# A change to a kernel

A Trainium2 kernel in Tile. Each change is traced through the code before it is run; then its result is given, and at the end why.

## The inputs

From the reference program:

~~~python
kernel_name = 'mk_adj_preln_d4_adj_64_060e91'
~~~

The reference program's inputs, by name, type and shape:

~~~text
x: float32 [4096, 64]
adj: float32 [4096, 4096]
L0_gnn_W: float32 [64, 64]
L0_gnn_b: float32 [64]
L0_gnn_scale: float32 []
L0_gnn_Wq: float32 [64, 64]
L0_gnn_bq: float32 [64]
L0_gnn_scale_q: float32 []
L0_gnn_Wk: float32 [64, 64]
L0_gnn_bk: float32 [64]
L0_gnn_scale_k: float32 []
L0_gnn_att_bias: float32 []
L0_gnn_att_scale: float32 []
L1_gnn_weight: float32 [64, 64]
L1_gnn_bias: float32 [64]
L2_gnn_t: float32 [1]
L3_gnn_W: float32 [64, 128]
~~~

## The kernel

This version passes the check below. Parts that the changes do not touch are left out, as marked.

~~~python
import random
from collections import deque
from contextlib import ExitStack
from types import SimpleNamespace
import concourse.bass as bass
import concourse.tile as tile
from concourse import mybir
from concourse.masks import make_identity
from concourse._compat import with_exitstack
F32 = mybir.dt.float32
BF16 = mybir.dt.bfloat16
FP8 = mybir.dt.float8e4
# ... lines 13 to 18 left out
PSUM = bass.MemoryType.PSUM
N = 4096
D = 64
P = 128
NT = N // P
IB = 512
NIB = N // IB
CI = IB // P
CG = 2
NG = NT // CG
# ... lines 29 to 45 left out
):
    nc = tc.nc
    cpool = ctx.enter_context(tc.tile_pool(name="const", bufs=1))
# ... lines 49 to 74 left out
    after = cpool.tile([P, P], BF16, name="after")
# ... lines 76 to 84 left out
    level = cpool.tile([P, 2], F32, name="level")
    for n, unit in enumerate((UNIT, 1.0)):
        nc.vector.memset(level[0:D, n : n + 1], unit * STEP / UP)
        nc.vector.memset(level[D:P, n : n + 1], unit / UP)
    turn_v = cpool.tile([P, 1], F32, name="turn_v")
    odd = cpool.tile([P, NIB * NT], F32, name="odd")
# ... lines 91 to 95 left out
    def model(general):
        sfx = "_g" if general else ""
        stack = ExitStack()
        def pool(name, bufs, on=stack, **kw):
            return on.enter_context(tc.tile_pool(name=name + sfx, bufs=bufs, **kw))
# ... lines 101 to 103 left out
        x_sb = main.tile([P, NT, D], F32, name="x_sb" + sfx)
        fa = main.tile([P, NT, D], F32, name="fa" + sfx)
        rdegs = main.tile([P, NT], F32, name="rdegs" + sfx)
        def rows_in(gr):
            r0, n = ROWS[gr]
            for r in range(r0, r0 + n, HR):
                rows = slice(r, r + HR)
                nc.sync.dma_start(out=x_sb[:, rows, :], in_=x[:, rows, :])
        rows_in(0)
        order0 = tuple(reversed(range(NIB)))
        first_cols = [g for r0, n in ROWS for g in range(r0 // CG, (r0 + n) // CG)]
        todo = [
            (ib, g) for ib in order0 for g in (first_cols if ib == order0[0] else range(NG))
        ]
        masks = {}
        def get_mask(mp, ib):
            masks[ib] = mp.tile([P, NT, IB], FP8, name=f"mask{ib}{sfx}")
        loaded = [0]
        def load_masks(n):
            while n and not general and loaded[0] < len(todo) and todo[loaded[0]][0] in masks:
                ib, g = todo[loaded[0]]
                nc.gpsimd.dma_start(out=masks[ib][:, g * CG : (g + 1) * CG, :], in_=adjt[ib, g])
                loaded[0] += 1
# ... lines 127 to 132 stand in the diff
        ck = None if general else pool("ck", 1)
        pm = pool("pm", 1, space=PSUM)
        mp0 = pool("mask_a", 1, side="right")
        for ib in order0[:EARLY]:
            get_mask(mp0, ib)
        l0 = ExitStack()
        kpool = pool("kpool", 1, l0)
        fb = kpool.tile([P, NT, D], F32, name="fb" + sfx)
        kt = kpool.tile([P, NT // 2, P], F32, name="kt" + sfx)
        def rows_tile(name, tag, on=epi, bufs=1, dtype=F32):
# ... lines 143 to 150 stand in the diff
                nc.vector.tensor_scalar(asb, acc, scale, None, ALU.mult)
            elif isinstance(scale, float):
                nc.scalar.activation(asb, acc, AF.Copy, scale=scale)
            else:
                nc.scalar.activation(asb, acc, AF.Identity, scale=scale)
            return asb
        def turned(asb, b, tag):
            if b is None:
                pt = pm.tile([P, CI, D], F32, tag="pr", name=f"pt{tag}{sfx}")
            else:
                pt = bank(b, f"pt{tag}", (P, CI, D))
            for c in range(CI):
                nc.tensor.matmul(
                    pt[:, c, :], asb[:, c * P : (c + 1) * P], fold, start=True, stop=True
                )
# ... lines 166 to 171 stand in the diff
        def rsqrt(v, tag, on=epi, n=CI, key=""):
            y, a = (small(f"rs_{a}{key}", tag, on, n) for a in "ya")
            nc.vector.tensor_scalar(
                y.bitcast(I32), v.bitcast(I32), -0.5, 1597463007.0, ALU.mult, ALU.add
            )
            for _ in range(3):
                nc.gpsimd.tensor_tensor(a, y, y, ALU.mult)
                nc.gpsimd.tensor_tensor(a, a, v, ALU.mult)
                nc.gpsimd.tensor_scalar(a, a, -0.5, 1.5, ALU.mult, ALU.add)
                nc.gpsimd.tensor_tensor(y, y, a, ALU.mult)
            return y
        def norm(rows, h, tag, table, up=UP):
            xr = x_sb[:, rows, :]
            st = small("st", tag)
            nc.vector.tensor_reduce(st, xr, AX.X, ALU.add)
            nc.vector.tensor_scalar(st, st, -1.0 / D, None, ALU.mult)
            yield
            xc = rows_tile("xc", tag)
            nc.gpsimd.tensor_tensor(xc, xr, bc(st, CI), ALU.add)
            yield
            sq = rows_tile("sq", tag)
            nc.scalar.activation(sq, xc, AF.Square)
            yield
            va = small("va", tag)
            nc.vector.tensor_reduce(va, sq, AX.X, ALU.add)
            if table:
                yield
                rs = small("rs", tag)
                nc.scalar.activation(
                    rs, va, AF.Sqrt, bias=eps if up == 1.0 else eps_up, scale=1.0 / D / up / up
                )
                yield
                nc.vector.reciprocal(rs, rs)
# ... lines 205 to 210 stand in the diff
            yield
        jobs = deque()
        def push(job, lag):
            jobs.append([job, lag])
        def step():
            for job in list(jobs):
                if job[0] is not None and next(job[0], jobs) is jobs:
                    job[0] = None
                job[1] -= 1
                if job[1] > 0:
                    break
            while jobs and jobs[0][0] is None and jobs[0][1] <= 0:
                jobs.popleft()
        ready = {}
        def need(layer, t):
            while t // CI not in ready.setdefault(layer, set()):
                assert jobs
# ... lines 228 to 233 left out
        def load(stream, ib, g, name):
            at = stream.tile([P, CG, IB], F32, tag="at", name=f"{name}_{ib}_{g}{sfx}")
            nc.sync.dma_start(out=at, in_=adjt[ib, g])
            return at
        checks = deque(() if general else range(NIB * NT))
        more = []
        def check(tiles=1):
            if not checks:
                return
            k = checks.popleft()
            ib, t = divmod(k, NT)
            if tiles == 2 and k % 2 == 0:
                checks.popleft()
                at = more[0].tile([P, CG, IB], F32, tag="ckw", name=f"ckw_{k}", bufs=more[1])
                nc.sync.dma_start(out=at, in_=adjt[ib, t // CG])
            else:
                at = ck.tile([P, IB], F32, tag="ck", name=f"ck_{k}", bufs=CHECKED)
                nc.sync.dma_start(out=at, in_=adjt[ib, t // CG][:, t % CG, :])
            nc.vector.scalar_tensor_tensor(
                at, at, 0.0, at, ALU.not_equal, ALU.not_equal, accum_out=odd[:, k : k + 1]
            )
# ... lines 255 to 258 left out
        pp = pool("pp0", 2, l0, space=PSUM)
        ppro = pool("pp_p", 1, pro_stack, space=PSUM)
        if not general:
# ... lines 262 to 264 left out
        if not general:
            more_in()
        brow = pro.tile([P, 3 * D], BF16, name="brow" + sfx)
        ones = pro.tile([P, P], BF16, name="ones" + sfx)
        nc.vector.memset(ones, 1.0)
        def bias_rows():
            v = vec[:, V_B : V_B + 3 * D]
            sel = pro.tile([P, 3], F32, name="sel" + sfx)
            high = pro.tile([P, 3 * D], BF16, name="high" + sfx)
            left, part = (
                pro.tile([P, 3 * D], F32, name=f"brow_{a}{sfx}") for a in ("left", "part")
            )
            total = pro.tile([P, 3 * D], F32, name="brow_sum" + sfx)
# ... lines 278 to 287 left out
        class Listing:
# ... lines 289 to 291 left out
            def add(self, engine, us, emit, *after, takes=(), frees=None, at=0.0):
                part = SimpleNamespace(
                    engine=engine, us=us, emit=emit, after=after, takes=takes, frees=frees, at=at,
                    n=len(self.parts), then=[], place=None,
                )
                for q in after:
                    q.then.append(part)
                self.parts.append(part)
                return part
            def plan(self, names, lead):
                busy, places = {}, dict.fromkeys(names, 0.0)
                at = [part.at for part in self.parts]
# ... lines 304 to 306 left out
                while able:
                    best = None
                    for part in able:
                        t, place = max(at[part.n], busy.get(part.engine, 0.0)), None
                        if part.takes:
                            free = [(places[n], n) for n in part.takes if places[n] is not None]
# ... lines 313 to 327 left out
                    order.append(part)
                    for q in part.then:
                        at[q.n] = max(at[q.n], end + self.HOP)
                        open_[q.n] -= 1
                        if not open_[q.n]:
                            able.append(q)
                assert len(order) == len(self.parts)
                return last, order, where
            def run(self, names):
                draw = random.Random(1)
                lead = [0.0] * len(self.parts)
                best = self.plan(names, lead)
                for _ in range(self.TRIALS):
                    other = list(lead)
                    for _ in range(draw.randint(1, 4)):
                        other[draw.randrange(len(other))] = draw.uniform(-2.0, 2.0)
                    plan = self.plan(names, other)
                    if plan[0] <= best[0]:
                        best, lead = plan, other
                for part in best[1]:
                    part.place = best[2][part.n]
                    part.emit(part)
# ... lines 350 to 359 left out
        TURN = ("pm", "pa")
        def turn_tile(part, name, shape=(P, CI, P)):
            on, tag = (pm, "pr") if part.place == "pm" else (pa0, "pa")
            return on.tile(list(shape), F32, tag=tag, name=name + sfx)
        def before0(todo, gr, bias):
# ... lines 365 to 369 left out
            def add(engine, us, emit, *after, **kw):
                return todo.add(engine, us, emit, *after, **kw)
# ... lines 372 to 375 left out
            def buffer(tag, name, shape):
                return pro.tile(shape, F32, tag=f"{tag}{gr}", name=f"{name}{gr}{sfx}")
# ... lines 378 to 410 left out
            at = (6.6, 14.5)[gr]
            last = None
            for u in HALF:
                last = add("DVE", 0.68, mean(u), *([last] if last else []), at=at + 0.9 * u)
# ... lines 415 to 441 left out
            def across(frm, name, needs, to, waits=()):
                done = []
                for u in HALF:
                    t = add("PE", 1.15, turned_half(frm, u, name), *needs[u], takes=TURN)
                    done.append(add("ACT", 0.6, laid(to, u, name), t, *waits, frees=t))
                return done
            ht = across(lambda u: v.xc[:, of(u), :], "h", [[x] for x in xn], "ht")
            def product(frm, pairs, n, first, start, name):
                w = n * D
                sets = K if n == 1 else HK
                def emit(_):
                    if start:
                        v.ps = ppro.tile([P, CG, IB], F32, tag="ps", name=f"ps_{name}{gr}{sfx}")
                        for s in range(2):
                            half = slice(s * D, (s + 1) * D)
                            nc.tensor.matmul(
                                v.ps[:, s, 0 : sets * w].rearrange("p (k d) -> p k d", d=w), ones[half, :],
# ... lines 459 to 461 left out
                    for k, pair in pairs:
                        for s in range(2):
                            half = slice(s * D, (s + 1) * D)
                            nc.tensor.matmul(
                                v.ps[:, s, k * w : (k + 1) * w], getattr(v, frm)[half, pair, :],
# ... lines 467 to 471 left out
            for u in HALF:
                pairs = [(k, k) for k in range(u * HK, (u + 1) * HK)]
                hs.append(
                    add(
                        "PE", 1.4, product("ht", pairs, 1, W_L, u == 0, "h"), ht[u], *hs, bias,
                        **({"takes": ("ps",)} if u == 0 else {}),
                    )
                )
            def h_out(u):
                def emit(_):
# ... lines 482 to 484 left out
                    nc.scalar.copy(
                        v.t[:, :, k, :], v.ps.rearrange("p s (k d) -> p s k d", d=D)[:, :, k, :]
# ... lines 487 to 539 left out
            def factors(name, frm, buf, n, scales, frm_parts, waits):
# ... lines 541 to 552 left out
                for j in range(n * len(HALF)):
                    sq.append(
                        add("ACT", 0.57, squares(name, frm, buf, n, j), sg, *waits, *sq[-1:])
                    )
                    rr.append(add("DVE", 0.62, norms(name, n, j), sq[-1], *rr[-1:]))
# ... lines 558 to 582 left out
            def q_out(u):
                def emit(_):
                    if u == 0:
                        v.tq = buffer("C", "tq", [P, len(HALF), 2, 2 * HK, D])
                    nc.scalar.copy(v.tq[:, u].rearrange("p s k d -> p s (k d)"), v.ps)
                return emit
            for u in HALF:
                pairs = [(k, u * HK + k) for k in range(HK)]
                qs.append(
                    add(
                        "PE", 1.4, product("hq", pairs, 2, W_QK, True, f"q{u}"), hq[u], *tq,
                        takes=("ps",),
                    )
                )
                tq.append(add("ACT", 1.02, q_out(u), qs[u], frees=qs[u]))
# ... lines 598 to 622 left out
            for u in HALF:
                kr.append(add("DVE", 0.65, qk_rows(u, 1, nc.vector), rq, *kr))
                krw.append(add("ACT", 0.23, qk_times(u, 1), kr[u]))
            for u in reversed(HALF):
                if lead:
                    q = add("DVE", 0.65, qk_rows(u, 0, nc.vector), rq)
                else:
                    q = add("POOL", 1.35, qk_rows(u, 0, nc.gpsimd), rq)
                fq[u] = add("ACT", 0.23, qk_times(u, 0), q)
            ktd = across(lambda u: v.kr[:, of(u), :], "k", [[x] for x in krw], None)
            return hw, fq, ktd
        def count_constants():
            tmp = epi.tile([P, 2, P], F32, tag="sup", name="tri")
            tri, diag = tmp[:, 0, :], tmp[:, 1, :]
            nc.gpsimd.memset(tri, 1.0)
            nc.gpsimd.affine_select(
                out=tri,
                in_=tri,
                compare_op=ALU.is_gt,
                fill=0.0,
                base=0,
                pattern=[[-1, P]],
# ... lines 645 to 650 stand in the diff
            yield
            wn = wxn_sb[:, 1, :]
            size = epi.tile([P, D], F32, tag="sq", name="wn_size")
# ... lines 654 to 659 stand in the diff
            yield
            bound, steps, turn = (small(f"wn_{a}", "", epi, 1) for a in ("b", "s", "t"))
            nc.vector.tensor_reduce(bound, pw, AX.X, ALU.max)
            nc.vector.tensor_scalar(bound, bound, 8.0, 2.0**-100, ALU.mult, ALU.max)
            EXP = 2.0**23
            nc.vector.tensor_scalar(
                steps.bitcast(I32), bound.bitcast(I32), 1.0 / EXP, 0.0, ALU.mult, ALU.add
            )
            nc.vector.tensor_scalar(
                turn.bitcast(I32), steps.bitcast(I32), -EXP, 278.0 * EXP, ALU.mult, ALU.add
            )
            nc.vector.tensor_scalar(
                turn_v.bitcast(I32), steps.bitcast(I32), EXP, -EXP, ALU.mult, ALU.add
            )
            nc.vector.tensor_scalar(wn, wn, turn, None, ALU.mult)
        stream0 = pool("stream0", 1, l0) if general else None
        spare, turn = [], [0]
        qts = {}
        def queries_turned(ib, pt):
            for c in range(CI):
                for s in range(2):
                    nc.tensor.matmul(
                        pt[s * D : (s + 1) * D, c, :], fa[:, ib * CI + c, :], ident,
                        start=True, stop=True, skip_group_check=True,
                    )
        def queries_laid(ib, pt):
            qt = work.tile([P, IB], F32, tag="qt", name=f"qt_{ib}{sfx}", bufs=2)
# ... lines 687 to 693 stand in the diff
            yield
            queries_laid(ib, pt)
        def rows0(ib, asb):
            tag = f"0_{ib}"
            rows = block(ib)
            yield
            yield
            pt = turned(asb, None, tag)
            yield
            sup = rows_tile("sup", tag)
            nc.scalar.copy(sup, pt)
            sq = rows_tile("sq", tag)
            nc.scalar.activation(sq, pt, AF.Square)
            yield
            inn = small("inn", tag)
            nc.vector.tensor_reduce(inn, sq, AX.X, ALU.add)
            nc.vector.scalar_tensor_tensor(inn, sq[:, :, 0], -2.0, inn, ALU.mult, ALU.add)
            nc.vector.scalar_tensor_tensor(inn, inn, -1.0, inn, ALU.mult, ALU.max)
            nc.vector.tensor_scalar(inn, inn, 1e-8, None, ALU.max)
            rs = rsqrt(inn, tag)
            nc.gpsimd.tensor_tensor(sup, sup, bc(rs, CI), ALU.mult)
# ... lines 715 to 723 stand in the diff
            )
        def scores(ib, g):
            turn[0] = (turn[0] + 1) % 3
            on = spare[0] if spare and turn[0] == 0 else pp
            ps = on.tile([P, CG, IB], F32, tag="pp", name=f"ps_{ib}_{g}{sfx}")
            for c in range(CG):
                half = slice(c * D, (c + 1) * D)
                nc.tensor.matmul(
                    ps[:, c, :], kt[half, g, :], qts[ib][half, :], start=True, stop=True
                )
            return ps
        def sigmoids(ps):
# ... lines 736 to 742 stand in the diff
                at = load(stream0, ib, g, "at0")
                nc.vector.tensor_tensor(att, ps, at, ALU.mult)
                nc.vector.tensor_scalar(mask, at, 0.0, None, ALU.not_equal, saturate=False)
            else:
                nc.vector.tensor_tensor(att, ps, mask, ALU.mult)
            return att
        def gather(acc, lhs, g, rhs, at):
            for c in range(CG):
                t = g * CG + c
                nc.tensor.matmul(
                    acc[c * D : (c + 1) * D, :], lhs[:, t, :], rhs[:, c, :],
                    start=(at == 0), stop=(at == NG - 1), skip_group_check=True,
                )
        def first_rows_and_block():
            listing = Listing()
            add = listing.add
            bias = add("POOL", 3.8, lambda _: bias_rows(), at=6.5)
            for n in range(0 if general else len(todo) * EARLY // NIB * 5 // 8):
                add("POOL", 0.56, lambda _: load_masks(1), at=2.2 * max(n - 5, 0))
            made = [before0(listing, gr, bias) for gr in range(len(ROWS))]
            v = SimpleNamespace(att=[], pt={}, acc=None, at=0)
            asked = {}
            last = NIB - 1
            def turn_q(ib):
                def emit(part):
                    v.pt[ib] = turn_tile(part, f"pq_{ib}")
                    queries_turned(ib, v.pt[ib])
                return emit
            for ib in (last, last - 1):
                hw, fq, ktd = made[0]
                q = add(
                    "PE", 1.2, turn_q(ib), fq[max(fq)], *asked.values(), takes=TURN
                )
                asked[ib] = add(
                    "ACT", 0.6, lambda _, ib=ib: queries_laid(ib, v.pt[ib]), q, frees=q
                )
# ... lines 779 to 784 stand in the diff
                hw, fq, ktd = made[gr]
                u = (g * CG - ROWS[gr][0]) // HR
                tile = SimpleNamespace(ib=ib, g=g)
                begun = n >= NG
                def emit_scores(_, tile=tile):
                    tile.ps = scores(tile.ib, tile.g)
                def emit_masked(_, tile=tile):
                    tile.att = masked(tile.ib, tile.g, tile.ps)
                    v.att.append((tile.ib, tile.g, tile.att))
                def emit_gather(_, tile=tile):
                    gather(v.acc, fb, tile.g, tile.att, v.at)
                    v.at += 1
                sc = add(
                    "PE", 1.0, emit_scores, ktd[u], asked[ib], *(scored if begun else ()),
                    takes=("pp0", "pp1"),
                )
# ... lines 801 to 814 stand in the diff
            push(rows0(order0[0], evacuated(order0[0], acc, 0)), 10)
            pro_stack.close()
            mp1 = pool("mask_b", 1, side="right")
            for ib in order0[EARLY:]:
                get_mask(mp1, ib)
            spare.append(pool("pp1", 1, l0, space=PSUM))
            if not general:
                push(count_constants(), 1)
            asking = iter(())
# ... lines 824 to 844 stand in the diff
                            asking = queries(ib - 1)
# ... lines 846 to 855 stand in the diff
        s2b = None
# ... lines 857 to 862 stand in the diff
        def bank(b, name, shape=(P, IB)):
            return banks.tile(list(shape), F32, tag=f"bank{b}", name=name + sfx)
        SUMS = (2, 5, 6, 0, 1)
        sums_begun = [0]
        def next_sum(layer, ib):
            sums_begun[0] += 1
            return bank(SUMS[(sums_begun[0] - 1) % len(SUMS)], f"acc{layer}_{ib}")
        def flagged(flag):
            bad = small("bad", "")[:, 0:1]
            nc.vector.tensor_reduce(bad, odd, AX.X, ALU.add)
            for _ in range(6):
                yield
            pf = pm.tile([P, CI], F32, tag="pr", name="pf")
            nc.tensor.matmul(pf[0:1, 0:1], bad, one, start=True, stop=True)
            yield
            nc.vector.tensor_scalar(flag, pf[0:1, 0:1], 1.0, None, ALU.min)
        def rows1(ib, asb):
            tag = f"1_{ib}"
            rows = block(ib)
            xr = x_sb[:, rows, :]
            yield
            pt = pm.tile([P, CI, D], F32, tag="pr", name=f"pr{tag}{sfx}")
            for c in range(CI):
                nc.tensor.matmul(
                    pt[:, c, :], asb[:, c * P : (c + 1) * P], w_sb[:, W_1 : W_1 + D],
                    start=True, stop=True,
                )
            yield
            nc.vector.tensor_tensor(xr, xr, pt, ALU.add)
            yield
# ... lines 893 to 899 stand in the diff
        csb = None
        if not general:
            csb = late_parts.tile([P, IB], F32, name="csb")
            nc.gpsimd.memset(csb, 0.0)
        def degrees_of(blocks):
            yield
            n = len(blocks)
            pd = pm.tile([P, CI, n], F32, tag="pr", name=f"pd_{blocks[0]}")
            for c in range(CI):
                nc.tensor.matmul(
                    pd[:, c, :], csb[:, c * P : (c + 1) * P], unstep[:, 0:n], start=True, stop=True
                )
            yield
            rows = slice(blocks[0] * CI, (blocks[-1] + 1) * CI)
            to = rdegs[:, rows].rearrange("p (s c) -> p s c", s=n)
            nc.vector.tensor_scalar(to, pd.rearrange("p c s -> p s c"), 1.0, None, ALU.max)
            nc.vector.reciprocal(rdegs[:, rows], rdegs[:, rows])
# ... lines 917 to 925 left out
        FILLED, FIRST = 3, 24
        clock, made = [0], []
        ahead = deque((t, ib) for t in range(FIRST) for ib in range(FILLED))
        begun2 = {}
        def fill(n):
            for _ in range(n):
                if general or not ahead:
                    return
                t, ib = ahead[0]
                if not any(b == t // CI and at <= clock[0] for b, at in made):
# ... lines 936 to 939 left out
                nc.tensor.matmul(
                    begun2[ib], both(s2b, t), masks[ib][:, t, :],
                    start=(t == 0), stop=False, skip_group_check=True,
                )
        def weights(blocks, cnts, t):
            ws = []
            for s, (cnt, ib) in enumerate(zip(cnts, blocks)):
                w = work1.tile([P, IB], I16, tag=f"w{s}", name=f"w_{ib}_{t}{sfx}", bufs=3)
                if s == 1 and len(blocks) > 2:
                    nc.vector.tensor_scalar(w, cnt, 0.0, None, ALU.max)
                else:
                    nc.scalar.activation(w, cnt, AF.Relu)
                ws.append(w.bitcast(BF16))
            return ws
        with tc.manual_schedule():
            accs = {}
            def products(blocks, t, ws):
                if t == NT - 1:
                    for s, ib in enumerate(blocks):
                        accs[ib] = bank(3 + s, f"acc1_{ib}")
                need(1, t)
                for ib, w in zip(blocks, ws):
                    nc.tensor.matmul(
                        accs[ib], both(s2a, t), w, start=(t == NT - 1), stop=False,
                        skip_group_check=True,
# ... lines 965 to 971 stand in the diff
                        drain()
            late = None
            for blocks in GROUPS:
                cnts = [bank(s, f"cnt_{ib}") for s, ib in enumerate(blocks)]
                last = blocks is GROUPS[-1]
                for t in reversed(range(NT)):
                    for cnt, ib in zip(cnts, blocks):
                        count(cnt, ib, t, after)
                    ws = weights(blocks, cnts, t)
                    if last:
                        fill(1)
                    if late is not None:
                        products(*late)
                    if last:
                        fill(1)
                    for cnt, ib in zip(cnts, blocks):
                        if t > 0 or not general:
                            count(cnt, ib, t, rest)
                    if t == 0 and not general:
                        for s, cnt in enumerate(cnts):
# ... lines 992 to 996 left out
                    late = (blocks, t, ws)
                    check()
                    if last and t % 2:
                        check()
                    step()
                    clock[0] += 1
            products(*late)
# ... lines 1004 to 1007 left out
        stream2 = own_sb = v_sb3 = None
        if general:
            stream2 = pool("stream2", 2, l2)
            own_sb = epi2.tile([P, NT, D], F32, name="own" + sfx)
            v_sb3 = epi2.tile([P, NT, D], F32, name="v3" + sfx)
        if not general:
            more[:] = pool("ck2", 1, l2), 4
        beats, often = [0], [True, False, True, False, False]
        def beat():
            step()
            beats[0] += 1
            if often[beats[0] % len(often)]:
                check(2)
        def products23(acc, ib, ts, s2, rows32, layer):
            if general:
                for g in range(NG):
                    gather(acc, rows32, g, load(stream2, ib, g, f"at{layer}"), g)
                return
            for t in ts:
                need(layer, t)
                nc.tensor.matmul(
                    acc, both(s2, t), masks[ib][:, t, :],
# ... lines 1030 to 1033 left out
        def sums(layer, s2, rows32, done, begun, lead, split):
            for ib in range(0 if general else lead):
                if ib not in begun:
                    begun[ib] = next_sum(layer, ib)
                    products23(begun[ib], ib, list(range(split)), s2, rows32, layer)
            for ib in range(NIB):
                if ib in begun:
                    acc = begun[ib]
                    products23(acc, ib, list(range(split, NT)), s2, rows32, layer)
                else:
                    acc = next_sum(layer, ib)
                    products23(acc, ib, list(range(NT)), s2, rows32, layer)
                done(ib, acc)
                if general:
                    drain()
        def rows2(ib, asb):
            tag = f"2_{ib}"
            rows = block(ib)
            xr, h = x_sb[:, rows, :], fa[:, rows, :]
            yield
            yield
            pt = turned(asb, 3, tag)
            yield
            prod = rows_tile("prod", tag, epi2)
            nc.vector.tensor_tensor(prod, pt, h, ALU.mult)
            yield
            outer = small("inn", tag)
            nc.vector.tensor_reduce(outer, prod, AX.X, ALU.add)
            nc.vector.tensor_scalar(outer, outer, -0.01 / UP, 1.0, ALU.mult, ALU.add)
# ... lines 1063 to 1068 stand in the diff
            for c in range(CI // 2):
                nc.tensor.transpose(
                    pt[:, c, :], h3[:, 2 * c : 2 * c + 2, :].rearrange("p c d -> p (c d)"), ident
                )
            yield
            ht = epi2.tile([P, CI // 2, P], F32, tag="ht", name=f"ht{tag}{sfx}")
            nc.scalar.copy(ht, pt[:, 0 : CI // 2, :])
            yield
            pn = [bank(3 + s, f"pn{tag}_{s}", (P, 2 * CI, D)) for s in range(2)]
            for c in range(CI):
                s, k = c % 2, c // 2
                half = slice(s * D, (s + 1) * D)
                nc.tensor.matmul(
                    pn[s][:, 2 * k : 2 * k + 2, :].rearrange("p s d -> p (s d)"), ht[half, k, :],
                    wxn_sb[half, :, :].rearrange("p s d -> p (s d)"), start=True, stop=True,
                )
            yield
            own = (own_sb if general else fa)[:, rows, :]
            v = v_sb3[:, rows, :] if general else rows_tile("v", tag, epi2)
            for s in range(2):
                nc.scalar.copy(own[:, s::2, :], pn[s][:, 0 : CI : 2, :])
# ... lines 1090 to 1096 stand in the diff
            rows = block(ib)
            yield
            yield
            pt = turned(asb, 3 + ib % 2, tag)
            yield
            y = rows_tile("y", tag, epi2, 2)
            nc.vector.tensor_tensor(y, pt, bc(rdegs[:, rows], CI), ALU.mult)
            yield
            own = (own_sb if general else fa)[:, rows, :]
            nc.gpsimd.tensor_tensor(y, y, own, ALU.add)
            yield
            nc.vector.scalar_tensor_tensor(y, y, 0.0, x_sb[:, rows, :], ALU.max, ALU.add)
            (nc.sync if ib == NIB - 1 else nc.gpsimd).dma_start(out=out[:, rows, :], in_=y)
        def degrees(ib):
            pd = bank(3, f"pdg_{ib}", (P, CI))
            for g in range(NG):
                at = load(stream2, ib, g, "atd")
                for c in range(CI):
                    for d in range(CG):
                        nc.tensor.matmul(
                            pd[:, c : c + 1], at[:, d, c * P : (c + 1) * P], one,
                            start=(g == 0 and c == 0 and d == 0), stop=(g == NG - 1 and d == CG - 1),
                            skip_group_check=True,
                        )
            to = rdegs[:, block(ib)]
            nc.vector.tensor_scalar(to, pd, 1.0, None, ALU.max)
            nc.vector.reciprocal(to, to)
            nc.vector.tensor_scalar(to, to, turn_v, None, ALU.mult)
        flag = None
        sums_level = 1.0 / UP if general else level[:, 1:2]
        with tc.manual_schedule():
            def done2(ib, acc):
                push(rows2(ib, evacuated(ib, acc, 2, sums_level)), 6)
            def done3(ib, acc):
                nonlocal flag
                push(rows3(ib, evacuated(ib, acc, 3, sums_level)), 1)
                if ib == NIB - 2 and not general:
                    while checks:
                        check(2)
                    flag = cpool.tile([1, 1], I32, name="flag")
                    push(flagged(flag), 1)
            while ahead and not general:
                left = len(ahead)
                fill(4)
                clock[0] += len(ahead) == left
                beat()
            sums(2, s2b, fa, done2, begun2, 5, FIRST)
            if general:
# ... lines 1145 to 1151 stand in the diff
        return flag
    flag = model(False)
    any_odd = nc.values_load(flag[0:1, 0:1], min_val=0, max_val=1)
    with tc.If(any_odd > 0):
        model(True)
def kernel(
    x, adj, L0_gnn_W, L0_gnn_b, L0_gnn_scale, L0_gnn_Wq, L0_gnn_bq, L0_gnn_scale_q,
    L0_gnn_Wk, L0_gnn_bk, L0_gnn_scale_k, L0_gnn_att_bias, L0_gnn_att_scale,
    L1_gnn_weight, L1_gnn_bias, L2_gnn_t, L3_gnn_W,
):
    import numpy as np
    import concourse.bacc as bacc
    from concourse.bass_utils import run_bass_kernel_spmd
    def arr(a):
        return np.asarray(a)
    vecs = [
        L0_gnn_b, L0_gnn_bq, L0_gnn_bk, L1_gnn_bias,
        L0_gnn_scale, L0_gnn_scale_q, L0_gnn_scale_k, L0_gnn_att_bias, L0_gnn_att_scale,
# ... lines 1170 to 1174 left out
    arrays = {
        "x_dram": arr(x).reshape(NT, P, D).transpose(1, 0, 2),
        "adjt_dram": arr(adj).reshape(NIB, IB, NG, CG, P).transpose(0, 2, 4, 3, 1),
# ... lines 1178 to 1189 left out
    args = [
        nc.dram_tensor(k, v.shape, mybir.dt.from_np(v.dtype), kind="ExternalInput").ap()
        for k, v in arrays.items()
    ]
    args.append(nc.dram_tensor("out_dram", (P, NT, D), F32, kind="ExternalOutput").ap())
# ... lines 1195 to 1199 left out
~~~

## The check

Each version is built for the chip and then run in the instruction-level simulator with its race detector on. The run must end, and the outputs must be finite and agree with the reference within bounds. A version can fail by a data race, a semaphore race, a deadlock, NaN or inf, wrong values, a read of memory that it has not written, or a refusal by the build. The simulator fills memory that was never written with NaN and refuses most reads of bytes that still belong to an earlier tile. Tile gives a tile its slot at its first write; tiles of one tag take their slots in the order in which the code first writes them, while other ready work may be reordered; a deadlock over slots is found when the kernel is built.

## Change 1, to the kernel above

~~~diff
--- before.py
+++ after.py
@@ -127,6 +127,7 @@
                 n -= 1
         EARLY = 4
         CHECKED = 3
+        ATTS = 2 if general else 4
         parts = pool("parts", 1)
         s2a = parts.tile([P, NT, 2, D], FP16, name="s2a" + sfx)
         epi = pool("epi", 1)
@@ -143,8 +144,9 @@
             return on.tile([P, CI, D], dtype, tag=name, name=f"{name}{tag}{sfx}", bufs=bufs)
         def small(name, tag, on=epi, n=CI):
             return on.tile([P, n], F32, tag=name, name=f"{name}{tag}{sfx}")
-        def evacuated(ib, acc, layer, scale=None, vector=False):
-            asb = epi.tile([P, IB], F32, tag="asb", name=f"asb{layer}_{ib}{sfx}", bufs=3)
+        def evacuated(ib, acc, layer, scale=None, vector=False, third=False):
+            on, bufs = (evac, 1) if third else (epi, 2)
+            asb = on.tile([P, IB], F32, tag="asb", name=f"asb{layer}_{ib}{sfx}", bufs=bufs)
             if scale is None:
                 nc.scalar.copy(asb, acc)
             elif vector:
@@ -166,6 +168,8 @@
             return pt
         def split(h, s2, rows):
             nc.gpsimd.tensor_scalar(s2[:, rows, 0, :], h, 1.0 / STEP, None, ALU.mult)
+            yield
+            yield
             nc.vector.scalar_tensor_tensor(
                 s2[:, rows, 1, :], s2[:, rows, 0, :], -STEP, h, ALU.mult, ALU.add
             )
@@ -205,6 +209,7 @@
             else:
                 nc.vector.tensor_scalar(va, va, 1.0 / D / up / up, EPS / up / up, ALU.mult, ALU.add)
                 rs = rsqrt(va, tag)
+                yield
                 yield
                 yield
             nc.vector.scalar_tensor_tensor(h, xc, 0.0, bc(rs, CI), ALU.max, ALU.mult)
@@ -645,6 +650,8 @@
                 channel_multiplier=1,
             )
             yield
+            yield
+            yield
             nc.vector.tensor_scalar(diag, ident, float(MAX_NEIGH * 128), None, ALU.mult)
             nc.vector.scalar_tensor_tensor(after, tri, -128.0, diag, ALU.mult, ALU.add)
             nc.vector.tensor_scalar(rest, after, -1.0, -128.0, ALU.mult, ALU.add)
@@ -654,6 +661,8 @@
             nc.vector.scalar_tensor_tensor(size, wn, -1.0, wn, ALU.mult, ALU.max)
             lanes = epi.tile([P, P], F32, tag="res", name="wn_lanes")
             nc.gpsimd.memset(lanes, 1.0)
+            yield
+            yield
             yield
             pw = pm.tile([P, D], F32, tag="pr", name="pw")
             nc.tensor.matmul(pw, lanes[0:D, :], size[0:D, :], start=True, stop=True)
@@ -687,7 +696,7 @@
             nc.scalar.copy(qt, pt.rearrange("p c i -> p (c i)"))
             qts[ib] = qt
         def queries(ib):
-            for _ in range(9):
+            for _ in range(6):
                 yield
             pt = pm.tile([P, CI, P], F32, tag="pr", name=f"pq_{ib}{sfx}")
             queries_turned(ib, pt)
@@ -715,9 +724,11 @@
             nc.gpsimd.tensor_tensor(x_sb[:, rows, :], x_sb[:, rows, :], sup, ALU.add)
             yield
             yield
+            yield
+            yield
             h = fa[:, rows, :]
             yield from norm(rows, h, tag, False)
-            split(h, s2a, rows)
+            yield from split(h, s2a, rows)
             ready.setdefault(1, set()).add(ib)
             nc.gpsimd.tensor_tensor(
                 x_sb[:, rows, :], x_sb[:, rows, :], over_rows(bias1, CI), ALU.add
@@ -736,7 +747,7 @@
             nc.scalar.activation(ps, ps, AF.Sigmoid, bias=att_c, scale=att_a)
         def masked(ib, g, ps):
             att = work.tile(
-                [P, CG, IB], F32, tag="att", name=f"att_{ib}_{g}{sfx}", bufs=2 if general else 3
+                [P, CG, IB], F32, tag="att", name=f"att_{ib}_{g}{sfx}", bufs=ATTS
             )
             mask = masks[ib][:, g * CG : (g + 1) * CG, :]
             if general:
@@ -779,6 +790,7 @@
             def make_room(_):
                 v.acc = pa0.tile([P, IB], F32, tag="pa", name=f"acc0_{last}{sfx}")
             room = add("PE", 0.0, make_room, asked[last], takes=("pa",))
+            slots = tuple(f"att{n}" for n in range(ATTS))
             scored, spread = [], []
             for n, (ib, g) in enumerate(todo[: NG + 2]):
                 gr = next(i for i, (r0, m) in enumerate(ROWS) if r0 <= g * CG < r0 + m)
@@ -801,14 +813,14 @@
                 sg = add("ACT", 1.2, lambda _, tile=tile: sigmoids(tile.ps), sc)
                 mu = add(
                     "DVE", 1.25, emit_masked, sg, *(spread if begun else ()), frees=sc,
-                    takes=("att0", "att1") if general else ("att0", "att1", "att2"),
+                    takes=slots,
                 )
                 if begun:
                     continue
                 scored.append(sc)
                 spread.append(mu)
                 add("PE", 1.0, emit_gather, mu, hw[u], room, frees=mu)
-            listing.run(("pm", "pa", "ps", "pp0", "pp1", "att0", "att1", "att2"))
+            listing.run(("pm", "pa", "ps", "pp0", "pp1", *slots))
             return v.acc, v.att[-2:]
         with tc.manual_schedule():
             acc, late = first_rows_and_block()
@@ -824,21 +836,22 @@
             def on():
                 step()
                 next(asking, None)
-            for k in range(NG + 2, len(todo) + 2, 2):
+            sizes = [2] * 8 if general else [3, 3, 3, 3, 2, 2]
+            sizes = sizes[:-1] + (NIB - 2) * sizes + [0]
+            k, done = NG + 2, NG
+            for size in sizes:
                 now = []
-                for d in range(2):
-                    if k < len(todo):
-                        ib, g = todo[k + d]
-                        ps = scores(ib, g)
-                        sigmoids(ps)
-                        now.append((ib, g, masked(ib, g, ps)))
+                for ib, g in todo[k : k + size]:
+                    ps = scores(ib, g)
+                    sigmoids(ps)
+                    now.append((ib, g, masked(ib, g, ps)))
                     load_masks(1)
-                    if d == 0 and not general:
-                        on()
-                if k % 8:
-                    check()
-                for n, (ib, g, att) in enumerate(late):
-                    at = (k - 2 + n) % NG
+                    k += 1
+                    if k % 8 in (2, 5, 7):
+                        check()
+                    on()
+                for ib, g, att in late:
+                    at = done % NG
                     if at == 0:
                         acc = pa0.tile([P, IB], F32, tag="pa", name=f"acc0_{ib}{sfx}")
                         if ib > 0:
@@ -846,10 +859,8 @@
                     gather(acc, fb, g, att, at)
                     if at == NG - 1:
                         push(rows0(ib, evacuated(ib, acc, 0)), 10)
+                    done += 1
                 late = now
-                on()
-                if general:
-                    on()
             if general:
                 drain()
         l0.close()
@@ -857,6 +868,7 @@
         if not general:
             late_parts = pool("parts_b", 1)
             s2b = late_parts.tile([P, NT, 2, D], FP16, name="s2b")
+        evac = pool("evac", 1)
         l1 = ExitStack()
         work1 = pool("work1", 1, l1)
         banks = pool("banks", 1, space=PSUM)
@@ -893,7 +905,7 @@
             h = fa[:, rows, :]
             yield from norm(rows, h, tag, True)
             if not general:
-                split(h, s2b, rows)
+                yield from split(h, s2b, rows)
                 ready.setdefault(2, set()).add(ib)
                 made.append((ib, clock[0] + 2))
             nc.vector.scalar_tensor_tensor(xr, h, -0.1 / UP, xr, ALU.mult, ALU.add)
@@ -965,7 +977,7 @@
                     )
                 if t == 0:
                     for s, ib in enumerate(blocks):
-                        push(rows1(ib, evacuated(ib, accs[ib], 1, level[:, 0:1], s == 1)), 5)
+                        push(rows1(ib, evacuated(ib, accs[ib], 1, level[:, 0:1], s == 1, s == 2)), 5)
                     if not general:
                         push(degrees_of(blocks), 3)
                     if general:
@@ -1063,6 +1075,7 @@
             yield
             nc.gpsimd.tensor_tensor(xr, xr, bc(outer, CI), ALU.add)
             yield
+            yield
             h3 = rows_tile("sup", tag)
             yield from norm(rows, h3, tag, True, 1.0)
             pt = bank(4, f"ph{tag}", (P, CI, P))
@@ -1090,7 +1103,7 @@
                 nc.scalar.copy(v[:, s::2, :], pn[s][:, 1 : CI : 2, :])
             yield
             if not general:
-                split(v, s2a, rows)
+                yield from split(v, s2a, rows)
                 ready.setdefault(3, set()).add(ib)
         def rows3(ib, asb):
             tag = f"3_{ib}"
@@ -1126,10 +1139,10 @@
         sums_level = 1.0 / UP if general else level[:, 1:2]
         with tc.manual_schedule():
             def done2(ib, acc):
-                push(rows2(ib, evacuated(ib, acc, 2, sums_level)), 6)
+                push(rows2(ib, evacuated(ib, acc, 2, sums_level, third=ib % 3 == 2)), 6)
             def done3(ib, acc):
                 nonlocal flag
-                push(rows3(ib, evacuated(ib, acc, 3, sums_level)), 1)
+                push(rows3(ib, evacuated(ib, acc, 3, sums_level, third=ib % 3 == 2)), 1)
                 if ib == NIB - 2 and not general:
                     while checks:
                         check(2)
@@ -1145,7 +1158,7 @@
                 for ib in range(NIB):
                     degrees(ib)
             often[:] = [True, False]
-            sums(3, s2a, v_sb3, done3, {}, 3, FIRST)
+            sums(3, s2a, v_sb3, done3, {}, 4, FIRST)
             drain()
         l2.close()
         stack.close()
~~~

### Trace

1. The hunks, in order.
- `ATTS` is 2 (general) or 4; tag `att` in pool `work` goes from 3 to 4 slots on the fast path.
- `evacuated`: tag `asb` in `epi` drops from 3 slots to 2; `third=True` takes one slot in a new pool `evac`.
- `split` becomes a generator with two yields; its three callers use `yield from`.
- Extra yields in `norm`, `count_constants` (two places), `rows0`, `rows2`; `queries` waits 6 yields instead of 9.
- `slots` replaces the literal att names in `Listing`.
- The layer 0 loop runs by `sizes`, with `k`, `done`, new `check()` and `on()` placement.
- `evac` is opened after `late_parts`, before `work1`.
- `third` is set for `s == 2` in layer 1 and `ib % 3 == 2` in layers 2 and 3.
- `sums(3, ...)` lead goes from 3 to 4 (PSUM banks `SUMS`).

2. Loop counts. `NT` = 32, `NG` = 16, `NIB` = 8, `len(todo)` = 128. The fast list sums to 16. `sizes[:-1]` sums to 14, six repeats give 96, so 110 tiles run from k = 18 to 128. The general list gives 14 + 96 = 110 too. `done` starts at 16 with `late` = todo[16], todo[17], so `at = done % NG` is 0 for g = 0 of block 6 and follows the todo index. The closing size 0 gathers todo[126:128] with `at` 14, 15. Every block's sum opens and closes once.

3. Do four `att` slots deadlock? Trip A writes 18, 19, 20 with 16, 17 not yet gathered: five tiles. Tile 20's DVE write needs the slot of 16. PE order is scores 18, 19, 20, gather 16, 17. Scores use three PSUM places (`pp` 2, `spare[0]` 1). Scores 20 takes the place in `spare[0]`, which no masked has read yet; scores 18 and 19 wait for places last read by masked 16 or 17, which need only slots gathered in the listing. So gather 16 runs, and masked 20 follows. Trip B: masked 21, 22, 23 need the slots of 17, 18, 19. Scores 22 reuses a place read by masked 19 or 20, scores 23 one read by masked 20 or 21; masked 21 needs only gather 17 of trip A. PE reaches gathers 18 to 20, and 22 and 23 proceed. In general the last score of a trip needs at worst the first masked of the trip, whose slot came from the trip before last. No cycle among these four stages.

4. Do jobs stepped by `on()` close a cycle? `on()` runs after each masked, so job instructions on PE sit ahead of the gathers that the second and third masked wait for. A PE job instruction emitted after the second masked that depended on DVE work queued behind that masked would hang. In `queries`, the PE turn takes tag `pr` (one slot) and reads `fa` of block ib−1, written in the prologue. For block 6: `acc0_6` opens at the end of trip A, `asking = queries(5)` is set, and six yields use `on()` after tiles 21 to 26; the turn is emitted after tile 27, first of a trip, and `queries_laid` after 28. The previous `pr` tile is `pt0_7`, read by ACT copy and Square, or `pw`, read by the DVE `tensor_reduce` into `bound`.

5. Trace of `count_constants`. `rows0(7)` is pushed with lag 10, so `step()` breaks after it for nine calls (tiles 18 to 26). The tenth call (tile 27) gives the first `next` to `count_constants`. Segment 1 is memset and select, two are empty, the `diag` lines come at tile 30, the `size`/`lanes` lines at 31, two empty, the `pw` matmul at tile 34, the reduce at 35. Trips are 18–20, 21–23, 24–26, 27–29, 30–31, 32–34, 35–37. The `pw` matmul follows the third masked (34), which waits for gather 30 behind it on PE. The matmul needs `size` (DVE, emitted after masked 31), `lanes` (GpSimd), and `pr` freed by the ACT copy of `pq_5` at tile 28. Masked 31 needs the slot of 27, whose gather is emitted at the end of trip 30–31, ahead of `pw`. `size` needs the `sq` slot from `norm`, emitted earlier. `lanes` uses tag `res`, which has no other user in the lines shown. The matmul is free to run.

6. `rows0` PE step. `turned` comes at the third `on()` after the push. For block 6 the push follows trip 32–34's gathers (30, 31), so `turned` follows tile 37, third of a trip; masked 36 and 37 wait on gathers 32, 33 behind it. It needs `pr` from `pw`, released by the reduce emitted after masked 35, and masked 35 needs only gather 31. It needs `asb`, an ACT copy emitted before. Both arrive. Later blocks repeat with period 16: `pq` is emitted after tile 43, its ACT copy after 44, `turned` after 53, with ACT-only releases. ACT sigmoids depend on scores emitted earlier on PE.

7. Is `qts[ib]` ready? Scores of block 5 start at tile 32; `queries_laid(5)` is emitted at tile 28. For block 4, `asking` is set after trip 32–34, laid after tile 42, needed at 48. That corrects step 6: `pq_4` comes after tile 41, first of trip 41–43, and its copy after 42; releases stay on ACT. Tag `qt` has 2 slots; `qt_4` replaces `qt_6`, whose last scores (31) are behind it.

8. Checks. `k % 8 in (2, 5, 7)` fires about 41 times against the old 41 (55 trips, three in four). The `while checks` loop in `done3` finishes the rest.

9. `asb` slots. Layer 0: one tile per 16 steps, consumed at step 3. Layer 1: s = 0, 1 fill the two `epi` slots, s = 2 takes `evac`; `GROUPS` is left out, and 32 steps separate groups. Layers 2 and 3 rotate epi, epi, evac, which again gives three live tiles. The last `rows0(0)` job is consumed by `step()` before layer 1 ends. Each `asb` is fully written by the copy before its read.

10. `split`. `ready...add(ib)` follows `yield from split`, so `need` still holds readers until both halves are emitted. In `rows0` the bias add to `x_sb` does not touch `h`. `made.append` also follows the split.

11. Lead 4. `SUMS` has five banks. Layer 3 opens four sums; the fifth belongs to layer 2's block 7, evacuated at `done2`. Block 4 takes that bank, block 5 that of block 0 after `done3(0)`. Banks 3 and 4 stay separate.

12. Space. `att` grows by 4096 bytes a partition, `asb` gives back 2048, `evac` adds 2048 only after `l0.close()`. Masks take 64 KiB early, 128 KiB later. The Trainium skill page "SBUF — State Buffer" gives about 208 KiB usable; the other pools are left out, so the total cannot be formed. Net growth is 2 KiB in layer 0 and at most that later.

13. Weighing. No fault is certain. The riskiest new access is the PE `pw` and `turned` matmuls placed ahead of gathers that DVE waits for; their inputs come after the first masked of a trip or earlier, whose slot `gather(acc, fb, g, att, at)` of the previous trip frees. SBUF space and unseen slot users remain open. A pass is forecast.

Verdict before the run: it passes the check (chance of passing: 66 in 100).

### Result

The version passed the check.

## Why change 1 passed

A near version deadlocked:

~~~text
DeadlockException: Deadlock detected!
Tile asb2_5_4646 (needed by I-4647, InstActivation from kernel.py::157) is waiting for a slot of tag 'asb' of pool 'epi' (bufs=2); all of that tag's slots are held by asb2_3_4532, asb2_4_4551.
Tile pt2_3_4671 (needed by I-4672, InstMatmult from kernel.py::165) is waiting for a slot of tag 'bank3' of pool 'banks' (bufs=1); all of that tag's slots are held by pn2_0_0_4634.
Tile ckw_186_4828 (needed by I-4829, InstDMACopy from kernel.py::253) is waiting for a slot of tag 'ckw' of pool 'ck2' (bufs=4); all of that tag's slots are held by ckw_178_4687, ckw_180_4715, ckw_182_4756, ckw_184_4787.
[cut]
~~~

From that version to this one:

~~~diff
--- before.py
+++ after.py
@@ -1140,8 +1140,8 @@
         with tc.manual_schedule():
             def done2(ib, acc):
-                push(rows2(ib, evacuated(ib, acc, 2, sums_level)), 6)
+                push(rows2(ib, evacuated(ib, acc, 2, sums_level, third=ib % 3 == 2)), 6)
             def done3(ib, acc):
                 nonlocal flag
-                push(rows3(ib, evacuated(ib, acc, 3, sums_level)), 1)
+                push(rows3(ib, evacuated(ib, acc, 3, sums_level, third=ib % 3 == 2)), 1)
                 if ib == NIB - 2 and not general:
                     while checks:
~~~

The weak place is `asb`: the change cuts the `epi` tag from 3 slots to 2, while `evacuated` is emitted on ScalarE right after each block's sum and `rows2` reads the tile only later, in `turned`. By the checker's stated rule, a tile's first write waits for a free slot of its tag, and a cycle over slots is found at build.

`third=ib % 3 == 2` sends blocks 2 and 5 to the one-slot pool `evac`, so layer 2 again has three places, as `bufs=3` gave the passing kernel.

The near version lacks it in `done2` and `done3`. Its message shows `asb2_5_4646` waiting on `asb2_3_4532` and `asb2_4_4551`. `asb2_3_4532` is freed by `turned` into `pt2_3_4671`, which waits for tag `bank3`, held by `pn2_0_0_4634`. The readers of `pn[s]` are the `nc.scalar.copy(own[:, s::2, :], ...)` and `nc.scalar.copy(v[:, s::2, :], ...)` lines, likely queued on ScalarE behind I-4647, whose number falls between 4634 and 4671; the message is cut and does not name them. The `ckw` wait is likely a consequence. With `third`, block 5 waits only on block 2's tile.

Whether `done3` needs `third` is not run. The near version built no program; the simulator pass settles nothing about the chip.

The trace in hindsight. Step 9 decided it: "epi, epi, evac" restores three places, though the `bank3` cycle was not traced. Step 13 named the PE matmuls as riskiest; the near run points at `asb`.

True: step 6, `turned` "follows tile 37". `count_constants` entered with lag 1 and is down to −8, so `step()` does not break after it at tile 35; `rows0(6)` advances at 35, 36, 37, and `turned` follows two yields, so tile 37 stands, but step 7's "laid after tile 42, needed at 48" and step 6's "`pq` after tile 43" are both false on the query tiles, as is step 7's tile 41 for `pq_4`. Tile 32 is gathered at the end of trip 35–37, not 32–34, so `asking` is set after tile 37, the six yields use tiles 38 to 43, `pq_4` is emitted after tile 44 and laid after tile 45, still ahead of its use at 48. Step 8 also miscounts the old loop: `range(NG + 2, len(todo) + 2, 2)` has 56 passes and called `check()` 42 times, against 41 now.

Steps 9 and 12 rested on left-out lines (`GROUPS`, pool sizes); the pass settles slots and space.

To carry over. When a change lowers `bufs` of a tag written by an evacuating copy and read several steps later by a deferred job, count the tiles live at every caller. Check whether the waiting copy sits on its engine ahead of the instruction that frees the PSUM slot its reader needs.
